# A change to a kernel

A Trainium2 kernel in Tile. Each change is traced through the code before it is run; then its result is given, and at the end why.

## The inputs

The reference program's inputs, by name, type and shape:

~~~text
L0_attn_hidden_states: float32 [2, 1024, 256]
L0_attn_Wqkv_w: float32 [4096, 256]
L0_attn_Wqkv_b: float32 [4096]
L0_attn_lambda_q1: float32 [128]
L0_attn_lambda_k1: float32 [128]
L0_attn_lambda_q2: float32 [128]
L0_attn_lambda_k2: float32 [128]
L0_attn_subln_w: float32 [256]
L0_attn_out_w: float32 [256, 2048]
L0_attn_out_b: float32 [256]
L0_ffn_W1: float32 [1024, 256]
L0_ffn_W2: float32 [256, 1024]
L0_ffn_W3: float32 [1024, 256]
L1_attn_Wq: float32 [256, 256]
L1_attn_bq: float32 [256]
L1_attn_Wk: float32 [256, 256]
L1_attn_bk: float32 [256]
L1_attn_Wv: float32 [256, 256]
L1_attn_bv: float32 [256]
L1_attn_Wo: float32 [256, 256]
L1_attn_bo: float32 [256]
L1_ffn_w12: float32 [8, 256, 256]
L1_ffn_w3: float32 [8, 256, 128]
L1_ffn_router_w: float32 [8, 256]
L1_ffn_expert_bias: float32 [8]
L1_ffn_sw1: float32 [1024, 256]
L1_ffn_sw2: float32 [1024, 256]
L1_ffn_sw3: float32 [256, 1024]
~~~

## The kernel

This version passes the check below. Parts that the changes do not touch are left out, as marked.

~~~python
# ... lines 1 to 12 stand in the diff
PSUM = bass.MemoryType.PSUM
P = 128
B, S, D = 2, 1024, 256
NT = B * S
NCH = NT // P
NB = NT // 512
CB = S // P
EPS = 1e-5
NEG = -1.0e30
G = 4
HD = 128
LAMBDA_INIT = 0.8 - 0.6 * math.exp(-0.3 * 1)
QSCALE = HD ** -0.5
FF = 1024
# ... lines 27 to 46 stand in the diff
        nc.sync.dma_start(out=xc, in_=t["x"][c * P : (c + 1) * P, :])
# ... lines 48 to 64 stand in the diff
    def load(pool, shape, src, name, tag=None, bufs=None):
        w = pool.tile(shape, F32, tag=tag or name, name=name, bufs=bufs)
        nc.sync.dma_start(out=w, in_=src)
        return w
    def rsqrt(dst, src, scale, n):
        nc.gpsimd.tensor_scalar(dst, src, scale, EPS, ALU.mult, ALU.add)
        nc.gpsimd.tensor_tensor(dst, dst, neg_half[:, :n], ALU.pow)
    def layernorm(xc, dst=None):
        st = small.tile([P, 6], F32, tag="ln_st", name="ln_st")
        nc.vector.bn_stats(st, xc)
        mv = small.tile([P, 2], F32, tag="ln_mv", name="ln_mv")
        nc.vector.bn_aggr(mv, st)
        rs = small.tile([P, 1], F32, tag="ln_rs", name="ln_rs")
        rsqrt(rs, mv[:, 1:2], 1.0, 1)
        nc.vector.tensor_scalar(
            xc if dst is None else dst, xc, mv[:, 0:1], rs, ALU.subtract, ALU.mult
        )
    def transposed(blk):
        xt = xtp.tile([P, 2, 512], F32, tag="xt", name=f"xt{blk}")
        for kc in range(2):
            pt = ps_bank("pxt")
            for c in range(4):
                nc.tensor.transpose(
                    pt[:, c * P : (c + 1) * P],
                    xs[blk * 4 + c][:, kc * P : (kc + 1) * P],
                    ident,
                )
            if kc == 0:
                nc.scalar.copy(xt[:, kc, :], pt)
            else:
                nc.vector.tensor_copy(xt[:, kc, :], pt)
        return xt
    def project(dst, w, cols, xt):
        for kc in range(2):
            nc.tensor.matmul(
# ... lines 100 to 105 stand in the diff
    wk = l0.enter_context(tc.tile_pool(name="wk", bufs=2))
    def load_group(g):
        return load(wgp, [P, 2, 1024], t["wqkv"][g], f"wg{g}", tag="wg")
    wg_next = load_group(0)
    bqk = load(l0c, [P, 24], t["bqk"], "bqk")
    bv = load(l0c, [P, 1024], t["bv"].partition_broadcast(P), "bv")
    lam4 = load(l0c, [P, 4, HD], t["lam"].partition_broadcast(P), "lam4")
    outw = load(l0c, [P, 16, D], t["outw"].rearrange("(c p) n -> p c n", p=P), "outw")
    sub = load(l0c, [P, 2], t["subln"], "sub")
    outb = load(const, [P, D], t["outb"].partition_broadcast(P), "outb")
    w1 = load(wf, [P, 2, FF], t["w1"].rearrange("(k p) f -> p k f", p=P), "w1", tag="wa")
    w3 = load(wf, [P, 2, FF], t["w3"].rearrange("(k p) f -> p k f", p=P), "w3", tag="wb")
    had = load(l0c, [P, P], t["had"], "had")
    bqs = l0c.tile([P, 16], F32, tag="bqs", name="bqs")
    nc.vector.tensor_scalar(bqs, bqk[:, :16], QSCALE, None, ALU.mult)
    lprod = l0c.tile([P, 2, HD], F32, tag="lprod", name="lprod")
    nc.vector.tensor_tensor(lprod, lam4[:, 0:2, :], lam4[:, 2:4, :], ALU.mult)
    lsum = l0c.tile([P, 2], F32, tag="lsum", name="lsum")
    nc.vector.tensor_reduce(lsum, lprod, AX.X, ALU.add)
    lexp = l0c.tile([P, 2], F32, tag="lexp", name="lexp")
    nc.scalar.activation(lexp, lsum, AF.Exp)
    neglam = l0c.tile([P, 1], F32, tag="neglam", name="neglam")
    nc.vector.scalar_tensor_tensor(
        neglam, lexp[:, 1:2], LAMBDA_INIT, lexp[:, 0:1], ALU.subtract, ALU.subtract
    )
    outw_v = outw.rearrange("p (h e) n -> p h e n", e=2)
    for e in range(2):
        nc.gpsimd.tensor_scalar(
            outw_v[:, :, e, :], outw_v[:, :, e, :], sub[:, e : e + 1],
            1.0 - LAMBDA_INIT, ALU.mult, ALU.mult,
        )
    xts = [transposed(blk) for blk in range(NB)]
    for c in range(NCH):
        nc.gpsimd.tensor_tensor(xs[c], xs[c], outb, ALU.add)
    def hadamard_w2():
        raw = qkv.tile([P, NF, D], F32, tag="q", name="w2raw", bufs=3)
        nc.sync.dma_start(out=raw, in_=t["w2"].rearrange("(c p) n -> p c n", p=P))
        tmp = qkv.tile([P, NF, D], F32, tag="q", name="w2tmp", bufs=3)
        dst = wf.tile([P, NF, D], F32, tag="wc", name="w2h")
        for f2 in range(NF // 2):
            pw = ps_bank("pw2")
# ... lines 147 to 154 left out
        src, to = tmp, dst
        for h in (1, 2, 4):
# ... lines 157 to 160 left out
            src, to = to, src
        return dst
    def l0_project(g, b, wg):
        qs = []
        for hh in range(2):
            q = qkv.tile([P, 2, S], F32, tag="q", name=f"q{g}{b}{hh}", bufs=3)
            for m in range(2):
                i = 2 * hh + m
                for n in range(2):
                    pq = ps_bank("pq")
                    project(pq, wg, bass.ts(i, P), xts[2 * b + n])
                    nc.scalar.activation(
                        q[:, m, n * 512 : (n + 1) * 512], pq, AF.Identity,
                        bias=bqs[:, 4 * g + i : 4 * g + i + 1], scale=QSCALE,
                    )
            qs.append(q)
        k = qkv.tile([P, 2, S], F32, tag="k", name=f"k{g}{b}")
        for m in range(2):
            for n in range(2):
                pk = ps_bank("pk")
                project(pk, wg, bass.ds(512 + m * P, P), xts[2 * b + n])
                j = 16 + 2 * g + m
                nc.vector.tensor_scalar(
                    k[:, m, n * 512 : (n + 1) * 512], pk, bqk[:, j : j + 1], None, ALU.add
                )
        v = qkv.tile([P, CB, D], F32, tag="v", name=f"v{g}{b}")
        for c in range(CB):
            pv = ps_bank("pv")
            xt = xts[2 * b + c // 4]
            for kc in range(2):
                nc.tensor.matmul(
                    pv[:, :D], lhsT=xt[:, kc, bass.ts(c % 4, P)],
                    rhs=wg[:, kc, 768:1024], start=kc == 0, stop=kc == 1,
                )
            nc.vector.tensor_tensor(
                v[:, c, :], pv[:, :D], bv[:, g * D : (g + 1) * D], ALU.add
            )
        return qs, k, v
    def l0_scores(q, k, qi, hh, r1):
        w = (qi + 1) * P
        es = []
        ssum = small.tile([P, 2], F32, tag="ssum", name="ssum")
        for m in range(2):
            sc = ps_wide("sc")
            scf = sc.rearrange("p a n -> p (a n)")
            for k0 in range(0, w, 512):
                k1 = min(k0 + 512, w)
                nc.tensor.matmul(
                    scf[:, k0:k1], lhsT=q[:, m, bass.ts(qi, P)], rhs=k[:, m, k0:k1],
# ... lines 210 to 216 stand in the diff
            e = wk.tile([P, S], F32, tag=f"e{m}", name=f"e{m}")
            nc.scalar.activation(
                e[:, :w], scf[:, :w], AF.Exp, bias=nm, accum_out=ssum[:, m : m + 1]
            )
            es.append(e)
        rr = small.tile([P, 2], F32, tag="rr", name="rr")
        nc.vector.reciprocal(rr, ssum)
        cf = small.tile([P, 1], F32, tag="cf", name="cf")
        nc.vector.tensor_scalar(
            cf, ssum[:, 0:1], neglam, rr[:, 1:2], ALU.mult, ALU.mult
        )
        nc.vector.tensor_copy(r1[:, hh : hh + 1], rr[:, 0:1])
        nc.vector.scalar_tensor_tensor(
            es[0][:, :w], es[1][:, :w], cf, es[0][:, :w], ALU.mult, ALU.add
        )
        return es[0]
    def l0_values(p, v, qi, hh, po):
        pT = wk.tile([P, S], F32, tag="pT", name="pT")
        for k0 in range(0, qi + 1, 4):
            n = min(4, qi + 1 - k0)
            pt = ps_bank("ppt")
            for i in range(n):
                nc.tensor.transpose(pt[:, bass.ts(i, P)], p[:, bass.ts(k0 + i, P)], ident)
            if k0 == 0:
                nc.scalar.copy(pT[:, : n * P], pt[:, : n * P])
            else:
                nc.vector.tensor_copy(pT[:, k0 * P : (k0 + n) * P], pt[:, : n * P])
        for kc in range(qi + 1):
            nc.tensor.matmul(
                po[:, hh * D : (hh + 1) * D], lhsT=pT[:, bass.ts(kc, P)], rhs=v[:, kc, :],
                start=kc == 0, stop=kc == qi,
            )
    def l0_out(g, c, po, r1):
        ss = small.tile([P, 2], F32, tag="ss", name="ss")
        sq = wk.tile([P, D], F32, tag="sq", name="sq")
        for hh in range(2):
            nc.scalar.activation(
                sq, po[:, hh * D : (hh + 1) * D], AF.Square,
                scale=r1[:, hh : hh + 1], accum_out=ss[:, hh : hh + 1],
            )
        rs = small.tile([P, 2], F32, tag="rs", name="rs")
        rsqrt(rs, ss, 1.0 / D, 2)
        nc.gpsimd.tensor_tensor(rs, rs, r1, ALU.mult)
        on = wk.tile([P, 4, P], F32, tag="on", name="on")
# ... lines 261 to 265 left out
        pt = ps_bank("pot")
        for i in range(4):
            nc.tensor.transpose(pt[:, bass.ts(i, P)], on[:, i, :], ident)
        oT = wk.tile([P, 4, P], F32, tag="oT", name="oT")
        nc.scalar.copy(oT.rearrange("p c n -> p (c n)"), pt)
        py = ps_bank("py")
        for i in range(4):
            nc.tensor.matmul(
                py[:, :D], lhsT=oT[:, i, :], rhs=outw[:, 4 * g + i, :],
                start=i == 0, stop=i == 3,
            )
        nc.vector.tensor_tensor(xs[c], xs[c], py[:, :D], ALU.add)
        if g == G - 1:
            layernorm(xs[c])
    values, outs = deque(), deque()
    w2h = None
    for g in range(G):
# ... lines 283 to 285 left out
        for b in range(B):
            if g == 1 and b == 0:
                w2h = hadamard_w2()
            qs, k, v = l0_project(g, b, wg)
            for qi in range(CB):
                r1 = small.tile([P, 2], F32, tag="r1", name="r1")
                hold = {}
                for hh in range(2):
                    p = l0_scores(qs[hh], k, qi, hh, r1)
                    if values:
                        values.popleft()()
                    if outs and hh == 1:
                        outs.popleft()()
                    def step(p=p, v=v, qi=qi, hh=hh, hold=hold, g=g, b=b, r1=r1):
                        if hh == 0:
                            hold["po"] = ps_bank("po")
                        l0_values(p, v, qi, hh, hold["po"])
                        if hh == 1:
                            outs.append(lambda: l0_out(g, b * CB + qi, hold["po"], r1))
                    values.append(step)
    while values:
        values.popleft()()
    while outs:
        outs.popleft()()
    l0.close()
    wl = ctx.enter_context(tc.tile_pool(name="wl", bufs=1))
    wq = load(wl, [P, 2, 512], t["wq"].rearrange("(k p) f -> p k f", p=P), "wq")
    wkk = load(wl, [P, 2, 512], t["wk"].rearrange("(k p) f -> p k f", p=P), "wkk")
    wv = load(wl, [P, 2, D], t["wv"].rearrange("(k p) f -> p k f", p=P), "wv")
# ... lines 315 to 330 stand in the diff
            sg = wp.tile([P, 512], F32, tag="sg", name="sg")
# ... lines 332 to 529 stand in the diff
            allow_small_or_imprecise_dtypes=True,
        )
        def route(xt):
            def tl(name, n=E):
                return small.tile([P, 4, n], F32, tag="rt_" + name, name="rt_" + name, bufs=2)
            def wide(a):
                return a.to_broadcast([P, 4, E])
            pr = ps_bank("pr")
            prv = pr[:, : 4 * E].rearrange("p (c e) -> p c e", e=E)
            for c in range(4):
                for kc in range(2):
                    nc.tensor.matmul(
                        prv[:, c, :], lhsT=xt[:, kc, bass.ts(c, P)], rhs=wr[:, kc, :],
                        start=kc == 0, stop=kc == 1,
                    )
            sc = tl("sc")
            nc.scalar.activation(sc, prv, AF.Sigmoid)
            sel = tl("sel")
            nc.vector.tensor_tensor(
                sel, sc, be.unsqueeze(1).to_broadcast([P, 4, E]), ALU.add
            )
            picked = []
            for i in range(2):
                mx = tl(f"mx{i}", 1)
                nc.vector.tensor_reduce(mx, sel, AX.X, ALU.max)
                cand = tl(f"cand{i}")
                nc.vector.tensor_tensor(cand, sel, wide(mx), ALU.is_equal)
                nc.vector.tensor_tensor(cand, cand, rank, ALU.mult)
                first = tl(f"first{i}", 1)
                nc.vector.tensor_reduce(first, cand, AX.X, ALU.max)
                oh = tl(f"oh{i}")
                nc.vector.tensor_tensor(oh, cand, wide(first), ALU.is_equal)
                picked.append(oh)
                if i == 0:
                    nc.vector.scalar_tensor_tensor(
                        sel, oh, -3.0e38, sel, ALU.mult, ALU.add
                    )
            comb = tl("comb")
            nc.vector.tensor_tensor(comb, picked[0], picked[1], ALU.add)
            nc.vector.tensor_tensor(comb, comb, sc, ALU.mult)
            tot = tl("tot", 1)
            nc.vector.tensor_reduce(tot, comb, AX.X, ALU.add)
            nc.vector.tensor_scalar(tot, tot, 1e-9, None, ALU.add)
            nc.vector.reciprocal(tot, tot)
            nc.vector.tensor_tensor(comb, comb, wide(tot), ALU.mult)
            return comb
        def f1_down(blk, hS, hR, comb):
            for c in range(4):
                xc = xs[4 * blk + c]
                po = ps_bank("pd1")
                for f in range(NF):
                    nc.tensor.matmul(
                        po[:, :D], lhsT=hS[:, f, bass.ts(c, P)], rhs=sw3[:, f, :],
                        start=f == 0, stop=f == NF - 1,
                    )
                nc.vector.tensor_tensor(xc, xc, po[:, :D], ALU.add)
                for e2 in range(E // 2):
                    pe = ps_bank("pe1")
                    for i in range(2):
                        nc.tensor.matmul(
                            pe[:, i * D : (i + 1) * D],
                            lhsT=hR[:, 2 * e2 + i, bass.ts(c, P)], rhs=we3[:, 2 * e2 + i, :],
                            start=True, stop=True,
                        )
                    for i in range(2):
                        e = 2 * e2 + i
                        nc.vector.scalar_tensor_tensor(
                            xc, pe[:, i * D : (i + 1) * D], comb[:, c, e : e + 1], xc,
                            ALU.mult, ALU.add,
                        )
                y = wp.tile([P, D], F32, tag="y", name="y")
                layernorm(xc, y)
                c0 = (4 * blk + c) * P
                nc.sync.dma_start(out=out[c0 : c0 + P, :], in_=y)
        prev = None
# ... lines 605 to 617 stand in the diff
        f1_down(*prev)
def _arrays(i):
    import numpy as np
    a = {k: np.asarray(v) for k, v in i.items()}
    f = np.float32
    w = a["L0_attn_Wqkv_w"]
    groups = []
    for g in range(G):
        rows = np.concatenate(
            [
                w[g * 512 : (g + 1) * 512],
                w[2048 + g * 256 : 2048 + (g + 1) * 256],
                w[3072 + g * 256 : 3072 + (g + 1) * 256],
            ]
        )
        groups.append(rows.T.reshape(2, P, 1024).transpose(1, 0, 2))
    bias = a["L0_attn_Wqkv_b"]
    had = np.ones((1, 1), f)
# ... lines 636 to 655 stand in the diff
        "bqk": bias[:3072].reshape(24, P).T,
        "bv": bias[3072:],
        "lam": np.stack(
            [a["L0_attn_lambda_" + n] for n in ("q1", "q2", "k1", "k2")]
        ),
        "outw": a["L0_attn_out_w"].T,
        "outb": a["L0_attn_out_b"],
        "subln": a["L0_attn_subln_w"].reshape(2, P).T,
        "w1": a["L0_ffn_W1"].T,
# ... lines 665 to 677 stand in the diff
        "we3": a["L1_ffn_w3"].transpose(0, 2, 1).reshape(E * P, D),
        "wr": a["L1_ffn_router_w"].T,
        "be": a["L1_ffn_expert_bias"],
        "sw1": a["L1_ffn_sw1"].T,
        "sw2": a["L1_ffn_sw2"].T,
        "sw3": a["L1_ffn_sw3"].T,
    }
    return {k: np.ascontiguousarray(v) for k, v in d.items()}
def kernel(**inputs):
    import concourse.bacc as _bacc
    import concourse.tile as _tile
    from concourse.bass_utils import run_bass_kernel_spmd as _run
    nc = _bacc.Bacc("TRN2", target_bir_lowering=False, num_devices=1)
    arrays, args = {}, {}
    for name, a in _arrays(inputs).items():
        arrays[f"in_{name}_dram"] = a
        args[name] = nc.dram_tensor(
            f"in_{name}_dram", a.shape, mybir.dt.from_np(a.dtype), kind="ExternalInput"
        ).ap()
    out = nc.dram_tensor("out_dram", (NT, D), F32, kind="ExternalOutput").ap()
    with _tile.TileContext(nc) as tc:
        block_kernel(tc, args, out)
    r = _run(nc, [arrays], core_ids=[0])
    return r.results[0]["out_dram"].reshape(B, S, D)
~~~

## The check

Each version is built for the chip and then run in the instruction-level simulator with its race detector on. The run must end, and the outputs must be finite and agree with the reference within bounds. A version can fail by a data race, a semaphore race, a deadlock, NaN or inf, wrong values, a read of memory that it has not written, or a refusal by the build. The simulator fills memory that was never written with NaN and refuses most reads of bytes that still belong to an earlier tile. Tile gives a tile its slot at its first write; tiles of one tag take their slots in the order in which the code first writes them, while other ready work may be reordered; a deadlock over slots is found when the kernel is built. The race detector takes semaphore waits and drains, with what follows from them, as order. Queue order serves between TensorE's matmuls and transposes, except in the row-tile case below; on another engine it does not order a compute instruction's write after an earlier compute instruction's read, whatever the distance. It also counts as data races, when nothing orders them, two engines on one PSUM bank and 32-partition quadrant, reads included; two matmuls from different row tiles of one tiling mode into one bank and quadrant; and two Pool instructions in which different Q7 cores both read or both write the same 16 partitions, the cores being counted from each operand's start partition. A wait on an engine's compute instruction covers its earlier compute instructions. Most reads of SBUF or PSUM bytes last written under another tensor's name are refused, padding included.

## Change 1, to the kernel above

~~~diff
--- before.py
+++ after.py
@@ -1,12 +1,14 @@
 import math
 from collections import deque
 from contextlib import ExitStack
+from functools import partial
 import concourse.bass as bass
 import concourse.tile as tile
 from concourse import mybir
 from concourse.masks import make_identity
 from concourse._compat import with_exitstack
 F32 = mybir.dt.float32
+F32R = mybir.dt.float32r
 AF = mybir.ActivationFunctionType
 ALU = mybir.AluOpType
 AX = mybir.AxisListType
@@ -27,20 +29,36 @@
 NF = FF // P
 NH, DH = 16, 16
 NTL = 4
+RD = 4 * DH
+RS = RD + 2
+RM = RS + 2
 E = 8
+def spread(main, *others):
+    n = len(main)
+    done = [0] * len(others)
+    for i, step in enumerate(main):
+        step()
+        for j, o in enumerate(others):
+            want = (i + 1) * len(o) // n
+            while done[j] < want:
+                o[done[j]]()
+                done[j] += 1
 @with_exitstack
 def block_kernel(ctx: ExitStack, tc: tile.TileContext, t: dict, out: bass.AP):
     nc = tc.nc
     const = ctx.enter_context(tc.tile_pool(name="const", bufs=1))
     xpool = ctx.enter_context(tc.tile_pool(name="xpool", bufs=1))
-    xtp = ctx.enter_context(tc.tile_pool(name="xtp", bufs=5))
+    xtp = ctx.enter_context(tc.tile_pool(name="xtp", bufs=4))
     small = ctx.enter_context(tc.tile_pool(name="small", bufs=4))
     wf = ctx.enter_context(tc.tile_pool(name="wf", bufs=1))
-    ps = ctx.enter_context(tc.tile_pool(name="ps", bufs=2, space=PSUM))
+    psum = {}
+    def banks(stack, name, wide):
+        pool = stack.enter_context(tc.tile_pool(name=name, bufs=1, space=PSUM))
+        psum.update(pool=pool, wide=wide, bank=8 - 2 * wide)
     def ps_wide(name):
-        return ps.tile([P, 2, 512], F32, tag="s", name=name, bufs=2)
+        return psum["pool"].tile([P, 2, 512], F32, tag="s", name=name, bufs=psum["wide"])
     def ps_bank(name):
-        return ps.tile([P, 512], F32, tag="m", name=name, bufs=4)
+        return psum["pool"].tile([P, 512], F32, tag="m", name=name, bufs=psum["bank"])
     xs = []
     for c in range(NCH):
         xc = xpool.tile([P, D], F32, tag=f"x{c}", name=f"x{c}")
@@ -48,17 +66,17 @@
         xs.append(xc)
     ident = const.tile([P, P], F32, tag="ident", name="ident")
     make_identity(nc, ident)
-    mask_qk = const.tile([P, 2, P], F32, tag="mask_qk", name="mask_qk")
+    mask_qk = const.tile([P, P], F32, tag="mask_qk", name="mask_qk")
     nc.gpsimd.memset(mask_qk, 0.0)
     nc.gpsimd.affine_select(
         out=mask_qk, in_=mask_qk, compare_op=ALU.is_ge, fill=NEG, base=0,
-        pattern=[[0, 2], [-1, P]], channel_multiplier=1,
+        pattern=[[-1, P]], channel_multiplier=1,
     )
-    mask_kq = const.tile([P, 2, P], F32, tag="mask_kq", name="mask_kq")
+    mask_kq = const.tile([P, P], F32, tag="mask_kq", name="mask_kq")
     nc.gpsimd.memset(mask_kq, 0.0)
     nc.gpsimd.affine_select(
         out=mask_kq, in_=mask_kq, compare_op=ALU.is_ge, fill=NEG, base=0,
-        pattern=[[0, 2], [1, P]], channel_multiplier=-1,
+        pattern=[[1, P]], channel_multiplier=-1,
     )
     neg_half = const.tile([P, 2], F32, tag="neg_half", name="neg_half")
     nc.gpsimd.memset(neg_half, -0.5)
@@ -100,6 +118,7 @@
                 dst, lhsT=w[:, kc, cols], rhs=xt[:, kc, :], start=kc == 0, stop=kc == 1
             )
     l0 = ExitStack()
+    banks(l0, "ps0", 2)
     wgp = l0.enter_context(tc.tile_pool(name="wgp", bufs=2))
     l0c = l0.enter_context(tc.tile_pool(name="l0c", bufs=1))
     qkv = l0.enter_context(tc.tile_pool(name="qkv", bufs=2))
@@ -210,7 +229,7 @@
                     start=True, stop=True,
                 )
             nc.vector.tensor_tensor(
-                scf[:, w - P : w], scf[:, w - P : w], mask_qk[:, 0, :], ALU.add
+                scf[:, w - P : w], scf[:, w - P : w], mask_qk, ALU.add
             )
             nm = small.tile([P, 1], F32, tag="nm", name="nm")
             nc.vector.tensor_reduce(nm, scf[:, :w], AX.X, ALU.max, negate=True)
@@ -315,16 +334,14 @@
     wo = load(wl, [P, 2, D], t["wo"].rearrange("(k p) f -> p k f", p=P), "wo")
     bq1 = load(wl, [P, NTL], t["bq1"], "bq1")
     bk1 = load(wl, [P, NTL], t["bk1"], "bk1")
-    slope = load(wl, [P, NTL], t["slope"], "slope")
+    slope = load(wl, [P, 1], t["slope"], "slope")
+    sgn = load(wl, [P, 4], t["sgn"], "sgn")
     bv1 = load(wl, [P, D], t["bv1"].partition_broadcast(P), "bv1")
     bo1 = load(wl, [P, D], t["bo1"].partition_broadcast(P), "bo1")
-    w12 = load(wl, [P, 2, E * D], t["w12"].rearrange("(k p) f -> p k f", p=P), "w12")
-    we3 = load(wl, [P, E, D], t["we3"].rearrange("(e p) n -> p e n", p=P), "we3")
     wr = load(wl, [P, 2, E], t["wr"].rearrange("(k p) e -> p k e", p=P), "wr")
     be = load(wl, [P, E], t["be"].partition_broadcast(P), "be")
-    def gated(hp, wp, tag, n, wa, cols_a, wb, cols_b, xt):
-        hT = hp.tile([P, n, 512], F32, tag=tag, name=tag)
-        for f in range(n):
+    def gated(wp, hT, wa, cols_a, wb, cols_b, xt):
+        def step(f):
             pg = ps_wide("pg")
             project(pg[:, 0, :], wa, cols_a(f), xt)
             project(pg[:, 1, :], wb, cols_b(f), xt)
@@ -332,198 +349,293 @@
             nc.scalar.activation(sg, pg[:, 0, :], AF.Sigmoid)
             nc.vector.tensor_tensor(sg, sg, pg[:, 0, :], ALU.mult)
             nc.vector.tensor_tensor(hT[:, f, :], sg, pg[:, 1, :], ALU.mult)
-        return hT
-    with tc.tile_pool(name="h0p", bufs=2) as hp, tc.tile_pool(name="f0p", bufs=3) as wp:
-        def f0_down(blk, hT):
-            for c in range(4):
-                po = ps_bank("pd")
-                for f in range(NF):
+        return [partial(step, f) for f in range(hT.shape[1])]
+    mid = ExitStack()
+    big = mid.enter_context(tc.tile_pool(name="big", bufs=3))
+    banks(mid, "ps1", 3)
+    l1c = mid.enter_context(tc.tile_pool(name="l1c", bufs=1))
+    w1p = mid.enter_context(tc.tile_pool(name="w1p", bufs=2))
+    identr = l1c.tile([P, P], F32R, tag="identr", name="identr")
+    nc.vector.tensor_copy(identr, ident)
+    maskr = l1c.tile([P, P], F32R, tag="maskr", name="maskr")
+    nc.vector.tensor_copy(maskr, mask_kq)
+    va = l1c.tile([P, CB, NH, 32], F32, tag="va", name="va")
+    nc.gpsimd.memset(va, 0.0)
+    nc.gpsimd.memset(va[:, :, :, DH : DH + 1], 1.0)
+    osb = l1c.tile([P, CB, D], F32, tag="osb", name="osb")
+    def parts(f, sg):
+        hi = w1p.tile([P, S], F32R, tag="hi", name="hi", bufs=1)
+        nc.scalar.activation(hi, f, AF.Identity, scale=sg[:, 0:1])
+        nc.gpsimd.tensor_scalar(f, f, sg[:, 1:2], None, ALU.mult)
+        nc.gpsimd.tensor_tensor(f.bitcast(F32R), f, hi.bitcast(F32), ALU.add)
+    al = l1c.tile([P, S], F32, tag="al", name="al")
+    nc.gpsimd.iota(
+        al, pattern=[[1, S]], base=-(S - 1), channel_multiplier=0,
+        allow_small_or_imprecise_dtypes=True,
+    )
+    nc.gpsimd.tensor_scalar(al, al, slope, None, ALU.mult)
+    parts(al, sgn[:, 2:4])
+    def f0_gated(blk, to):
+        xt = transposed(blk)
+        hT = big.tile([P, NF, 512], F32, tag="big", name=f"h{blk}")
+        to.append(hT)
+        return gated(
+            w1p, hT, w1, lambda f: bass.ts(f, P), w3, lambda f: bass.ts(f, P), xt
+        )
+    def f0_down(blk, hT):
+        def step(c):
+            po = ps_bank("pd")
+            for f in range(NF):
+                nc.tensor.matmul(
+                    po[:, :D], lhsT=hT[:, f, bass.ts(c, P)], rhs=w2h[:, f, :],
+                    start=f == 0, stop=f == NF - 1,
+                )
+            xc = xs[4 * blk + c]
+            nc.vector.tensor_tensor(xc, xc, po[:, :D], ALU.add)
+            layernorm(xc)
+        return [partial(step, c) for c in range(4)]
+    def l1_begin(b, xt2):
+        def turn(n):
+            xt2.append(transposed(2 * b + n))
+            for c in range(4 * n, 4 * n + 4):
+                nc.gpsimd.tensor_tensor(xs[b * CB + c], xs[b * CB + c], bo1, ALU.add)
+        return [partial(turn, n) for n in range(2)]
+    def l1_values(xt2):
+        def step(c):
+            pv = ps_bank("pv1")
+            for kc in range(2):
+                nc.tensor.matmul(
+                    pv[:, :D], lhsT=xt2[c // 4][:, kc, bass.ts(c % 4, P)],
+                    rhs=wv[:, kc, :], start=kc == 0, stop=kc == 1,
+                )
+            nc.vector.tensor_tensor(
+                va[:, c, :, :DH],
+                pv[:, :D].rearrange("p (h e) -> p h e", e=DH),
+                bv1.rearrange("p (h e) -> p h e", e=DH),
+                ALU.add,
+            )
+        return [partial(step, c) for c in range(CB)]
+    def l1_project(tl, xt2, qk):
+        def side(i):
+            w, bias = ((wq, bq1), (wkk, bk1))[i]
+            f = w1p.tile([P, S], F32, tag="f", name="f", bufs=3)
+            qk.append(f)
+            for n in range(2):
+                pq = ps_bank("pq1")
+                project(pq, w, bass.ts(tl, P), xt2[n])
+                nc.vector.tensor_scalar(
+                    f[:, n * 512 : (n + 1) * 512], pq, bias[:, tl : tl + 1],
+                    (DH ** -0.5, 1.0)[i], ALU.add, ALU.mult,
+                )
+            parts(f, sgn[:, 0:2])
+        return [partial(side, 0), partial(side, 1)]
+    def l1_stack(u, qk, st):
+        def begin():
+            t_ = big.tile([P, 2, 2, S], F32R, tag="big", name=f"qk{u}")
+            nc.gpsimd.memset(t_[RD : RD + 32, :, :, :].bitcast(F32), 1.0)
+            st.extend([t_[:, 0, :, :], t_[:, 1, :, :]])
+        def head(j):
+            r = 64 * (u % 2) + 32 * j
+            h2 = 2 * (2 * (u % (2 * NTL)) + j)
+            for i, to, src, at, n in (
+                (0, 0, qk[0], r, 32), (0, 32, qk[0], r + DH, DH), (0, 32 + DH, qk[0], r, DH),
+                (1, 0, qk[1], r, 32), (1, 32, qk[1], r, 32), (1, RD, al, h2, 2),
+            ):
+                nc.sync.dma_start(
+                    out=st[i][to : to + n, j, :].bitcast(F32), in_=src[at : at + n, :]
+                )
+        return [begin, partial(head, 0), partial(head, 1)]
+    def l1_maxima(st):
+        mx = small.tile([P, CB, 2], F32, tag="mx", name="mx", bufs=2)
+        mp = small.tile([P, CB, 2, 2], F32, tag="mp", name="mp", bufs=2)
+        steps = []
+        def chunk(qi, k0, halves):
+            w = (qi + 1) * P
+            k1 = min(k0 + 512, w)
+            sc = ps_wide("sm")
+            for j in range(2):
+                nc.tensor.matmul(
+                    sc[:, j, : k1 - k0], lhsT=st[0][:RS, j, bass.ts(qi, P)],
+                    rhs=st[1][:RS, j, k0:k1], start=True, stop=True,
+                )
+            if k1 == w:
+                d = sc[:, :, k1 - k0 - P : k1 - k0]
+                nc.vector.tensor_tensor(
+                    d, d, mask_qk.unsqueeze(1).to_broadcast([P, 2, P]), ALU.add
+                )
+            to = mx[:, qi, :]
+            if w > 512:
+                to = small.tile([P, 2], F32, tag=f"mx{k0}", name="mxp")
+                halves.append(to)
+            nc.vector.tensor_reduce(
+                to.unsqueeze(2), sc[:, :, : k1 - k0], AX.X, ALU.max, negate=True
+            )
+            if len(halves) == 2:
+                nc.vector.tensor_tensor(mx[:, qi, :], halves[0], halves[1], ALU.min)
+        for qi in range(CB):
+            halves = []
+            for k0 in range(0, (qi + 1) * P, 512):
+                steps.append(partial(chunk, qi, k0, halves))
+        def end(half):
+            h4 = slice(4 * half, 4 * half + 4)
+            nc.vector.tensor_copy(mp[:, h4, :, 0].bitcast(F32R), mx[:, h4, :])
+            nc.vector.tensor_tensor(
+                mp[:, h4, :, 1], mx[:, h4, :], mp[:, h4, :, 0], ALU.subtract
+            )
+            pm = ps_bank("pm")
+            for i in range(4):
+                nc.tensor.transpose(
+                    pm[:4, bass.ts(i, P)],
+                    mp[:, 4 * half + i, :, :].rearrange("p j e -> p (j e)"), ident,
+                )
+            mT = w1p.tile([4, 512], F32, tag="mT", name="mT")
+            nc.scalar.copy(mT, pm[:4, :])
+            for j in range(2):
+                nc.scalar.dma_start(
+                    out=st[0][RS:RM, j, half * 512 : (half + 1) * 512].bitcast(F32),
+                    in_=mT[2 * j : 2 * j + 2, :],
+                )
+        return steps[:4] + [partial(end, 0)] + steps[4:] + [partial(end, 1)]
+    late, later = deque(), deque()
+    def l1_attend(u, st, hold):
+        h0 = 2 * (u % (2 * NTL))
+        r0 = 64 * (u % 2)
+        steps = []
+        def scores(qb, kc, pes):
+            q0 = max(kc * P, qb * 512)
+            w = (qb + 1) * 512 - q0
+            sc = ps_wide("sk")
+            for j in range(2):
+                nc.tensor.matmul(
+                    sc[:, j, :w], lhsT=st[1][:RM, j, bass.ts(kc, P)],
+                    rhs=st[0][:RM, j, q0 : q0 + w], start=True, stop=kc < 4 * qb,
+                )
+                if kc >= 4 * qb:
                     nc.tensor.matmul(
-                        po[:, :D], lhsT=hT[:, f, bass.ts(c, P)], rhs=w2h[:, f, :],
-                        start=f == 0, stop=f == NF - 1,
+                        sc[:, j, :P], lhsT=identr, rhs=maskr, start=False, stop=True
                     )
-                xc = xs[4 * blk + c]
-                nc.vector.tensor_tensor(xc, xc, po[:, :D], ALU.add)
-                layernorm(xc)
-        prev = None
-        for blk in range(NB):
-            xt = transposed(blk)
-            hT = gated(
-                hp, wp, "h", NF, w1, lambda f: bass.ts(f, P), w3, lambda f: bass.ts(f, P), xt
-            )
-            if prev is not None:
-                f0_down(*prev)
-            prev = (blk, hT)
-        f0_down(*prev)
-    sw1 = load(wf, [P, 2, FF], t["sw1"].rearrange("(k p) f -> p k f", p=P), "sw1", tag="wa")
-    sw2 = load(wf, [P, 2, FF], t["sw2"].rearrange("(k p) f -> p k f", p=P), "sw2", tag="wb")
-    sw3 = load(wf, [P, NF, D], t["sw3"].rearrange("(c p) n -> p c n", p=P), "sw3", tag="wc")
-    with ExitStack() as l1:
-        l1c = l1.enter_context(tc.tile_pool(name="l1c", bufs=1))
-        qk1 = l1.enter_context(tc.tile_pool(name="qk1", bufs=3))
-        w1p = l1.enter_context(tc.tile_pool(name="w1p", bufs=2))
-        pos = l1c.tile([P, S], F32, tag="pos", name="pos")
-        nc.gpsimd.iota(
-            pos, pattern=[[1, S]], base=-(S - 1), channel_multiplier=0,
-            allow_small_or_imprecise_dtypes=True,
-        )
-        va = l1c.tile([P, CB, NH, 32], F32, tag="va", name="va")
-        nc.gpsimd.memset(va, 0.0)
-        nc.gpsimd.memset(va[:, :, :, DH : DH + 1], 1.0)
-        mps = []
-        for i in range(2):
-            mp = l1c.tile([P, CB, 4, 32], F32, tag=f"mp{i}", name=f"mp{i}")
-            nc.gpsimd.memset(mp, 0.0)
-            mps.append(mp)
-        def l1_project(b, tl, xt2):
-            q = qk1.tile([P, S], F32, tag="q1", name=f"q1_{b}{tl}")
-            k = qk1.tile([P, S], F32, tag="k1", name=f"k1_{b}{tl}")
-            al = w1p.tile([P, S], F32, tag="al", name="al")
-            nc.vector.tensor_scalar(
-                al, pos, slope[:, tl : tl + 1], bk1[:, tl : tl + 1], ALU.mult, ALU.add
-            )
-            for n in range(2):
-                cols = slice(n * 512, (n + 1) * 512)
-                pq = ps_bank("pq1")
-                project(pq, wq, bass.ts(tl, P), xt2[n])
-                nc.vector.tensor_scalar(
-                    q[:, cols], pq, bq1[:, tl : tl + 1], DH ** -0.5, ALU.add, ALU.mult
-                )
-                pk = ps_bank("pk1")
-                project(pk, wkk, bass.ts(tl, P), xt2[n])
-                nc.vector.tensor_tensor(k[:, cols], al[:, cols], pk, ALU.add)
-            return q, k
-        def l1_maxima(q, k, mp):
-            for half in range(2):
-                for qi in range(4 * half, 4 * half + 4):
-                    w = (qi + 1) * P
-                    parts = []
-                    for jp in range(2):
-                        dst = mp[:, qi, 2 * jp : 2 * jp + 2, DH + 1 : DH + 2]
-                        for k0 in range(0, w, 512):
-                            k1 = min(k0 + 512, w)
-                            sc = ps_wide("sm")
-                            for jj in range(2):
-                                r = slice(32 * (2 * jp + jj), 32 * (2 * jp + jj) + 32)
-                                nc.tensor.matmul(
-                                    sc[:, jj, : k1 - k0], lhsT=q[r, bass.ts(qi, P)],
-                                    rhs=k[r, k0:k1], start=True, stop=True,
-                                )
-                            if k1 == w:
-                                d = sc[:, :, k1 - k0 - P : k1 - k0]
-                                nc.vector.tensor_tensor(d, d, mask_qk, ALU.add)
-                            if w <= 512:
-                                to = dst
-                            else:
-                                to = small.tile([P, 2, 1], F32, tag=f"mx{k0}", name="mx")
-                                parts.append(to)
-                            nc.vector.tensor_reduce(
-                                to, sc[:, :, : k1 - k0], AX.X, ALU.max, negate=True
-                            )
-                        if w > 512:
-                            nc.vector.tensor_tensor(dst, parts[-2], parts[-1], ALU.min)
-                pm = ps_bank("pm")
-                for i in range(4):
-                    nc.tensor.transpose(
-                        pm[:, bass.ts(i, P)],
-                        mp[:, 4 * half + i, :, :].rearrange("p j e -> p (j e)"), ident,
+            pe = w1p.tile([P, 2, 512], F32, tag="pe", name="pe", bufs=4)
+            nc.scalar.activation(pe[:, :, :w], sc[:, :, :w], AF.Exp)
+            pes.append((kc, w, pe))
+            if kc % 2:
+                while later:
+                    later.popleft()()
+                late.append(partial(values, qb, pes))
+                if len(late) > 1:
+                    late.popleft()()
+        def values(qb, pes):
+            if pes[0][0] == 0:
+                hold["po"] = ps_bank("po1")
+            for kc, w, pe in pes:
+                for j in range(2):
+                    r = r0 + 32 * j
+                    nc.tensor.matmul(
+                        hold["po"][r : r + 32, 512 - w :],
+                        lhsT=va[:, kc, h0 + j, :], rhs=pe[:, j, :w],
+                        start=kc == 0, stop=kc == 4 * qb + 3,
                     )
-                cols = slice(half * 512, (half + 1) * 512)
-                nc.vector.tensor_tensor(q[:, cols], q[:, cols], pm, ALU.add)
-        def l1_attend(tl, q, k, osb):
-            for qb in range(2):
-                po = ps_bank("po1")
-                nk = 4 * qb + 4
-                late = deque()
-                for kc in range(nk):
-                    q0 = max(kc * P, qb * 512)
-                    w = (qb + 1) * 512 - q0
-                    for jp in range(2):
-                        sc = ps_wide("sk")
-                        for jj in range(2):
-                            r = slice(32 * (2 * jp + jj), 32 * (2 * jp + jj) + 32)
-                            nc.tensor.matmul(
-                                sc[:, jj, :w], lhsT=k[r, bass.ts(kc, P)],
-                                rhs=q[r, q0 : q0 + w], start=True, stop=True,
-                            )
-                        if kc >= 4 * qb:
-                            nc.vector.tensor_tensor(
-                                sc[:, :, :P], sc[:, :, :P], mask_kq, ALU.add
-                            )
-                        pe = w1p.tile([P, 2, 512], F32, tag="pe", name="pe", bufs=3)
-                        nc.scalar.activation(pe[:, :, :w], sc[:, :, :w], AF.Exp)
-                        def av(pe=pe, kc=kc, jp=jp, w=w):
-                            for jj in range(2):
-                                j = 2 * jp + jj
-                                nc.tensor.matmul(
-                                    po[32 * j : 32 * j + 32, 512 - w :],
-                                    lhsT=va[:, kc, 4 * tl + j, :], rhs=pe[:, jj, :w],
-                                    start=kc == 0, stop=kc == nk - 1,
-                                )
-                        late.append(av)
-                        if len(late) > 1:
-                            late.popleft()()
-                while late:
-                    late.popleft()()
-                oT = w1p.tile([P, 512], F32, tag="oT1", name="oT1")
-                nc.scalar.copy(oT, po)
-                pt = ps_bank("pt1")
-                for i in range(4):
-                    nc.tensor.transpose(pt[:, bass.ts(i, P)], oT[:, bass.ts(i, P)], ident)
-                pv = pt.rearrange("p (a e) -> p a e", e=32)
-                rd = small.tile([P, 16, 1], F32, tag="rd", name="rd")
-                nc.vector.reciprocal(rd, pv[:, :, DH : DH + 1])
-                for i in range(4):
-                    nc.vector.tensor_tensor(
-                        osb[:, 4 * qb + i, tl * 64 : tl * 64 + 64].rearrange(
-                            "p (j e) -> p j e", e=DH
-                        ),
-                        pv[:, 4 * i : 4 * i + 4, :DH],
-                        rd[:, 4 * i : 4 * i + 4, :].to_broadcast([P, 4, DH]),
-                        ALU.mult,
-                    )
-        def l1_out(c, osb, i):
+            if kc == 4 * qb + 3:
+                if u % 2 == 0 and qb == 0:
+                    hold["oT"] = w1p.tile([P, 2, 512], F32, tag="oT1", name="oT1", bufs=1)
+                nc.scalar.copy(
+                    hold["oT"][r0 : r0 + 64, qb, :], hold["po"][r0 : r0 + 64, :]
+                )
+                if u % 2:
+                    later.append(partial(out, qb))
+        def out(qb):
+            pt = ps_bank("pt1")
+            for i in range(4):
+                nc.tensor.transpose(
+                    pt[:, bass.ts(i, P)], hold["oT"][:, qb, bass.ts(i, P)], ident
+                )
+            pv = pt.rearrange("p (a e) -> p a e", e=32)
+            rd = small.tile([P, 16, 1], F32, tag="rd", name="rd")
+            nc.vector.reciprocal(rd, pv[:, :, DH : DH + 1])
+            c0 = (h0 - 2) * DH
+            for i in range(4):
+                nc.vector.tensor_tensor(
+                    osb[:, 4 * qb + i, c0 : c0 + 64].rearrange("p (j e) -> p j e", e=DH),
+                    pv[:, 4 * i : 4 * i + 4, :DH],
+                    rd[:, 4 * i : 4 * i + 4, :].to_broadcast([P, 4, DH]),
+                    ALU.mult,
+                )
+        for qb in range(2):
+            for kc in range(4 * qb + 4):
+                if kc % 2 == 0:
+                    pes = []
+                steps.append(partial(scores, qb, kc, pes))
+        return steps
+    def flush():
+        while late or later:
+            (late or later).popleft()()
+    def l1_out(b):
+        def step(i):
+            xc = xs[b * CB + i]
             pt = ps_bank("pto")
             for kc in range(2):
                 nc.tensor.transpose(pt[:, bass.ts(kc, P)], osb[:, i, bass.ts(kc, P)], ident)
-            aT = w1p.tile([P, 2, P], F32, tag="aT", name="aT")
+            aT = w1p.tile([P, 2, P], F32, tag="aT", name="aT", bufs=1)
             nc.scalar.copy(aT.rearrange("p c n -> p (c n)"), pt[:, :D])
             py = ps_bank("py1")
             for kc in range(2):
                 nc.tensor.matmul(
                     py[:, :D], lhsT=aT[:, kc, :], rhs=wo[:, kc, :], start=kc == 0, stop=kc == 1
                 )
-            nc.vector.tensor_tensor(xs[c], xs[c], py[:, :D], ALU.add)
-            layernorm(xs[c])
-        for b in range(B):
-            xt2 = [transposed(2 * b + n) for n in range(2)]
-            for c in range(CB):
-                nc.gpsimd.tensor_tensor(xs[b * CB + c], xs[b * CB + c], bo1, ALU.add)
-            for c in range(CB):
-                pv = ps_bank("pv1")
-                for kc in range(2):
-                    nc.tensor.matmul(
-                        pv[:, :D], lhsT=xt2[c // 4][:, kc, bass.ts(c % 4, P)],
-                        rhs=wv[:, kc, :], start=kc == 0, stop=kc == 1,
-                    )
-                nc.vector.tensor_tensor(
-                    va[:, c, :, :DH],
-                    pv[:, :D].rearrange("p (h e) -> p h e", e=DH),
-                    bv1.rearrange("p (h e) -> p h e", e=DH),
-                    ALU.add,
-                )
-            osb = w1p.tile([P, CB, D], F32, tag="osb", name="osb", bufs=1)
-            prev = None
-            for tl in range(NTL):
-                q, k = l1_project(b, tl, xt2)
-                l1_maxima(q, k, mps[tl % 2])
-                if prev is not None:
-                    l1_attend(*prev, osb)
-                prev = (tl, q, k)
-            l1_attend(*prev, osb)
-            for c in range(CB):
-                l1_out(b * CB + c, osb, c)
-    with tc.tile_pool(name="h1p", bufs=2) as hp, tc.tile_pool(name="f1p", bufs=3) as wp:
+            nc.vector.tensor_tensor(xc, xc, py[:, :D], ALU.add)
+            layernorm(xc)
+        return [partial(step, i) for i in range(CB)]
+    NU = 2 * 2 * NTL
+    xt2 = [[], []]
+    st = [[] for _ in range(NU)]
+    qk = [[] for _ in range(NU // 2)]
+    hold = [{} for _ in range(NU // 2)]
+    hs = []
+    for blk in range(NB):
+        main = f0_gated(blk, hs)
+        beside = []
+        if blk:
+            beside.append(f0_down(blk - 1, hs[blk - 1]))
+        if blk == 3:
+            beside.append(
+                l1_begin(0, xt2[0]) + l1_project(0, xt2[0], qk[0])
+                + l1_stack(0, qk[0], st[0])
+            )
+        spread(main, *beside)
+    spread(f0_down(NB - 1, hs[NB - 1]), l1_values(xt2[0]), l1_stack(1, qk[0], st[1]))
+    sw1 = load(wf, [P, 2, FF], t["sw1"].rearrange("(k p) f -> p k f", p=P), "sw1", tag="wa")
+    sw2 = load(wf, [P, 2, FF], t["sw2"].rearrange("(k p) f -> p k f", p=P), "sw2", tag="wb")
+    sw3 = load(wf, [P, NF, D], t["sw3"].rearrange("(c p) n -> p c n", p=P), "sw3", tag="wc")
+    spread(l1_maxima(st[0]))
+    for u in range(NU):
+        b, up = divmod(u, 2 * NTL)
+        beside = []
+        if u + 1 < NU:
+            beside.append(l1_maxima(st[u + 1]))
+        if up == 0 and b:
+            beside.append(l1_out(b - 1))
+        nxt = []
+        if u % 2 == 0 and u + 2 < NU:
+            t2 = u // 2 + 1
+            b2 = t2 // NTL
+            if not xt2[b2]:
+                nxt += l1_begin(b2, xt2[b2])
+            nxt += l1_project(t2 % NTL, xt2[b2], qk[t2])
+        if u + 2 < NU:
+            nxt += l1_stack(u + 2, qk[u // 2 + 1], st[u + 2])
+        beside.append(nxt)
+        if up == 0 and b:
+            flush()
+            spread(l1_values(xt2[b]))
+        spread(l1_attend(u, st[u], hold[u // 2]), *beside)
+    flush()
+    spread(l1_out(B - 1))
+    mid.close()
+    with ExitStack() as f1:
+        banks(f1, "ps2", 2)
+        hp = f1.enter_context(tc.tile_pool(name="h1p", bufs=2))
+        wp = f1.enter_context(tc.tile_pool(name="f1p", bufs=3))
+        w12 = load(wp, [P, 2, E * D], t["w12"].rearrange("(k p) f -> p k f", p=P), "w12", bufs=1)
+        we3 = load(wp, [P, E, D], t["we3"].rearrange("(e p) n -> p e n", p=P), "we3", bufs=1)
         rank = wp.tile([P, 4, E], F32, tag="rank", name="rank", bufs=1)
         nc.gpsimd.iota(
             rank, pattern=[[0, 4], [-1, E]], base=E, channel_multiplier=0,
@@ -605,13 +717,15 @@
         for blk in range(NB):
             xt = transposed(blk)
             comb = route(xt)
-            hS = gated(
-                hp, wp, "hs", NF, sw1, lambda f: bass.ts(f, P), sw2, lambda f: bass.ts(f, P), xt
-            )
-            hR = gated(
-                hp, wp, "hr", E, w12, lambda f: bass.ds(f * D, P),
+            hS = hp.tile([P, NF, 512], F32, tag="hs", name="hs")
+            spread(gated(
+                wp, hS, sw1, lambda f: bass.ts(f, P), sw2, lambda f: bass.ts(f, P), xt
+            ))
+            hR = hp.tile([P, E, 512], F32, tag="hr", name="hr")
+            spread(gated(
+                wp, hR, w12, lambda f: bass.ds(f * D, P),
                 w12, lambda f: bass.ds(f * D + P, P), xt,
-            )
+            ))
             if prev is not None:
                 f1_down(*prev)
             prev = (blk, hS, hR, comb)
@@ -636,20 +750,19 @@
     while had.shape[0] < P:
         had = np.block([[had, had], [had, -had]]).astype(f)
     had = had * f(1.0 / np.sqrt(FF))
-    def padded(m):
-        p = np.zeros((D, NH, 32), f)
-        p[:, :, :DH] = m.reshape(D, NH, DH)
-        return p.reshape(D, NH * 32)
-    def rows(v, at=None, value=0.0):
-        p = np.zeros((NTL, 4, 32), f)
-        p[:, :, :DH] = v.reshape(NTL, 4, DH)
-        if at is not None:
-            p[:, :, at] = value
-        return p.reshape(NTL, P).T
+    def twice(m):
+        m = m.reshape(-1, NH, 1, DH)
+        return np.concatenate([m, m], axis=2).reshape(-1, NH * 32)
+    def rows(v):
+        return twice(v.reshape(1, -1)).reshape(NTL, P).T
     start = 2 ** (-(2 ** (-(math.log2(NH) - 3))))
     slopes = np.array([start * start**h for h in range(NH)], dtype=f)
-    slope = np.zeros((NTL, 4, 32), f)
-    slope[:, :, DH] = slopes.reshape(NTL, 4)
+    slope = np.zeros((P, 1), f)
+    slope[: 2 * NH, 0] = np.repeat(slopes, 2)
+    sgn = np.zeros((P, 4), f)
+    for c, low in ((0, np.arange(P) % 32 >= DH), (2, np.arange(P) % 2 == 1)):
+        sgn[:, c] = np.where(low, -1.0, 1.0)
+        sgn[:, c + 1] = low
     d = {
         "x": a["L0_attn_hidden_states"].reshape(NT, D),
         "wqkv": np.stack(groups),
@@ -665,13 +778,14 @@
         "w3": a["L0_ffn_W3"].T,
         "w2": a["L0_ffn_W2"].T,
         "had": had,
-        "wq": padded(a["L1_attn_Wq"]),
-        "wk": padded(a["L1_attn_Wk"]),
+        "wq": twice(a["L1_attn_Wq"]),
+        "wk": twice(a["L1_attn_Wk"]),
         "wv": a["L1_attn_Wv"],
         "wo": a["L1_attn_Wo"],
-        "bq1": rows(a["L1_attn_bq"], DH, DH**0.5),
-        "bk1": rows(a["L1_attn_bk"], DH + 1, 1.0),
-        "slope": slope.reshape(NTL, P).T,
+        "bq1": rows(a["L1_attn_bq"]),
+        "bk1": rows(a["L1_attn_bk"]),
+        "slope": slope,
+        "sgn": sgn,
         "bv1": a["L1_attn_bv"],
         "bo1": a["L1_attn_bo"],
         "w12": a["L1_ffn_w12"].reshape(E * D, D).T,
~~~

### Trace

1. Hunks, in order.
 - Imports: `partial`, `F32R`.
 - Constants RD=64, RS=66, RM=68; `spread`; `xtp` bufs 5→4; PSUM pools opened per phase by `banks`.
 - Masks become [P,P]; `banks(l0,"ps0",2)`; the L0 mask operand loses its index.
 - `slope` becomes [P,1], `sgn` is new, `w12`/`we3` move to the last phase; `gated` returns steps.
 - The middle is rewritten: `big` bufs 3, `ps1` with 3 wide and 2 single slots, `l1c`, `w1p`, float32r stacks, lagged values, `osb` allocated once.
 - The last phase opens `ps2`; its `gated` calls are spread.
 - Host arrays: `twice`, `rows`, `slope`, `sgn`.

2. PSUM. `bank = 8 - 2*wide`: L0 has 2×2+4 = 8 banks as before, the middle 3×2+2 = 8, the last phase 8. Each pool sits on a stack closed before the next opens (`l0.close()`, `mid.close()`).

3. Are two "m" slots enough in the middle? `po1` is held over several steps. Everything else (`pxt`, `pd`, `pq1`, `pm`, `pto`, `py1`, `pv1`) is written and evacuated inside one step, and `py1` needs `pto` only through `aT`, already copied. For `pt1`: the values step with kc==4qb+3 copies `po` and queues `out`; at the next odd kc, `while later` runs `out` before the next pair's values request a new `po1`. At most two are live.

4. `pe` bufs=4. After kc=1, two are pending; kc=2 and 3 make four; then `late.popleft()()` frees two before kc=4 (or the next qb or unit) writes. Exactly four, in code order, no cycle.

5. `big` has three slots, 16 KiB each. First writes run h0, h1, h2, h3, qk0, qk1, and so on. During blk 3, h2 is read by `f0_down`, h3 is filled and qk0 takes h1's slot. qk1 comes after h2's reads; qk2 in unit 0 after h3's. In unit u, st[u] is attended, st[u+1] gets maxima, st[u+2] is stacked: three. Last unit 15 stacks nothing.

6. `f` bufs=3: pair t+1 is projected in unit 2t, and st[2t+1] was stacked in unit 2t-1 (st[1] before unit 0). Two live. `xt` bufs=4: L0 holds four in `xts`; in blk 3 there are xt3 and the two of `xt2[0]`; in unit 6 `xt2[1]` takes two after `xt2[0]`'s last projection in unit 4. Closed.

7. `oT1` bufs=1: the next pair's tile is first written by values (qb 0, kc 2,3), run at qb=1, kc=1 of the even unit. The previous pair's `out(1)` is issued at kc=3 of qb 0. Earlier in code, so the slot frees. `out` reads all 128 partitions: the even unit wrote 0..63 for both qb, the odd 64..127. Its column base `(h0-2)*DH` for u=1 is 0, for u=7 is 192.

8. Does `hold["po"]` change under a lagged values step? Unit 0's last values run in unit 1 at kc=1; unit 1's first values, which replace it, run at kc=3. Correct bank each time. The two heads write different quadrants, so each `start` at kc=0 clears only its own bits by the Trainium skill's PSUM page, and w=512 there covers all columns.

9. Stack rows. Columns of `twice` give 32 rows a head; `parts` leaves round(f) in rows 0..15 (f×0 + hi) and f−round(f) in 16..31 (hi has sign −1). Query rows: hi, lo, lo, hi; key rows: hi, lo, hi, lo; the sum is all four products. Rows 64,65: query 1.0 from memset, key from `al[h2:h2+2]`, h2=2·head, matching `np.repeat(slopes, 2)` and the odd/even sign. Rows 66,67: key 1.0, query −max hi/lo. Unit 5, j=1: r=96, head 11, tile tl=2, local head 3: 4·2+3=11. Rows 96..127 are unwritten, but reads end at RM=68.

10. Maxima: steps are 4 for qi<4, end(0), 8, end(1). `end(0)` needs mx[0:4] only, written by then. Transposes of [P,4] fill `pm[:4]` rows in (j e) order; `mT[2*j : 2*j+2]` goes to rows 66:68 of j. Chunks read `[:RS]`, so the attending unit, one later, is the first reader of 66,67. `halves` fills per qi; the min of negated maxima is correct.

11. Mask by matmul: identr.T@maskr adds maskr[k,q] in columns :P, where q0=kc·P, the diagonal block. j picks a whole bank, so start in one does not clear the other. K=68 and K=128 both need the full 128-row tile, so no two row tiles meet in a bank. 0·(−1e30) is 0, hence no NaN.

12. Dtypes: stack DMAs view the destination as F32, matching the F32 sources, so no cast is asked of the SP queue. Matmuls have float32r on both sides. The −max low part is not rounded first, which costs at most a small fraction of a small term. The remaining question is whether the builder demands a float32r producer for bytes written through an F32 view; the Trainium skill does not say, and no printed line decides it.

13. Pool cores: the memset of partitions 64:96 starts at 64 while other Pool instructions, those of `parts` among them, start at 0, so different Q7 cores write the same 16 partitions whatever tile they use; the order between them is left to Tile. `va` memsets share one start partition.

14. Batch turn: at u=8 `flush()` runs all batch-0 values and outs, then `l1_values` rewrites `va`. `l1_out(0)` runs beside unit 8; `osb` is next written by `out` in unit 9. `l1_begin(1)` at unit 6 transposes xs before adding bo1, and xs[8..15] finished F0.

15. Space in the middle, bytes: const 2592, x 16384, xt 16384, wf 24576, small about 4300, wl 14560, big 49152, l1c 29696, w1p 46080; about 203,700 of about 212,800. The last phase, with `w12` and `we3` moved in, is near 174 KiB.

16. The slot counts, rows, masks and order all close. The riskiest new access is the float32r stack filled through F32 views, closed for written bytes by `nc.gpsimd.memset(t_[RD : RD + 32, ...])` and the `head` copies; the tight two-slot tag is closed by `while later`. A build refusal over float32r is the remaining risk. A pass is forecast.

Verdict before the run: it passes the check (chance of passing: 77 in 100).

### Result

The version passed the check. It also gave the right result on a Trainium2 chip.

## Why change 1 passed

A near version deadlocked:

~~~text
DeadlockException: Deadlock detected!
Tile qk7_9324 (needed by I-9325, InstMemset from kernel.py::435) is waiting for a slot of tag 'big' of pool 'big' (bufs=3); all of that tag's slots are held by qk4_8719, qk5_8870, qk6_9177.
Tile oT1_9239 (needed by I-9240, InstTensorCopy from kernel.py::538) is waiting for a slot of tag 'oT1' (without tag= or offset=, a tile's tag is its name) of pool 'w1p' (bufs=1); all of that tag's slots are held by oT1_8710.
[cut]
~~~

From that version to this one:

~~~diff
--- before.py
+++ after.py
@@ -497,5 +497,5 @@
                 )
         return steps[:4] + [partial(end, 0)] + steps[4:] + [partial(end, 1)]
-    late = deque()
+    late, later = deque(), deque()
     def l1_attend(u, st, hold):
         h0 = 2 * (u % (2 * NTL))
@@ -519,4 +519,6 @@
             pes.append((kc, w, pe))
             if kc % 2:
+                while later:
+                    later.popleft()()
                 late.append(partial(values, qb, pes))
                 if len(late) > 1:
@@ -540,5 +542,5 @@
                 )
                 if u % 2:
-                    late.append(partial(out, qb))
+                    later.append(partial(out, qb))
         def out(qb):
             pt = ps_bank("pt1")
@@ -564,4 +566,7 @@
                 steps.append(partial(scores, qb, kc, pes))
         return steps
+    def flush():
+        while late or later:
+            (late or later).popleft()()
     def l1_out(b):
         def step(i):
@@ -620,8 +625,8 @@
         beside.append(nxt)
         if up == 0 and b:
+            flush()
             spread(l1_values(xt2[b]))
         spread(l1_attend(u, st[u], hold[u // 2]), *beside)
-    while late:
-        late.popleft()()
+    flush()
     spread(l1_out(B - 1))
     mid.close()
~~~

The delicate place is the lagged work of `l1_attend`: `pe` has four slots, `oT1` one, the "m" tag two, `big` three. `late.popleft()()` removes one entry per odd kc, just as one is appended. In the near version `late.append(partial(out, qb))` put extra entries into that same queue, two per odd unit, so values and outs fell further behind the scores. An out that lags keeps `oT1` occupied while the next pair's copy needs it. The message shows this: oT1_9239 waits on oT1_8710, while the memset of qk7 waits on qk4, qk5 and qk6. The links between these two waits are cut; late reads of `pe`, holding back scores that read the stacks, are likely.

Here `later` takes the outs and `while later:` empties it at the next odd kc, before the next values step. The lag stays at one values step: two pending `pe` tiles plus two new ones. The previous pair's `out(1)` is written at kc=3 of qb 0, before the next pair's first `oT1` copy at kc=1 of qb 1. `flush()` before `l1_values` also keeps batch 0's values ahead of the rewrite of `va`; the near version stopped at the build, so that fault is not run. The rule, slots taken in code order with deadlocks found at build, is the stated Tile behaviour.

The trace in hindsight. Steps 3, 4 and 7 decided it: they count the "m" slots, the four `pe` tiles and the single `oT1`, and place each out before the next pair's first write, which is what the near version lost. Step 5 gives the three `big` slots, and step 14 the flush at u=8. The byte sums of step 15 recount to about 203,700 and 174 KiB. Step 12 left open whether a float32r matmul accepts bytes filled through an F32 view; the build, the simulator and the chip run settle that for this kernel. Step 16 ties `while later` only to the two-slot tag, though step 7 had already traced `oT1`.

To carry over. When deferred steps share a queue that pops one entry per trip, count entries added against entries popped over several units, and check that each reader of a one-slot tag is issued before that tag's next first write, and before a shared buffer is rewritten at a batch turn.
